# A change to a kernel

A Trainium2 kernel in Tile for eight cores. Each change is traced through the code before it is run; then its result is given, and at the end why.

## The inputs

From the reference program:

~~~python
kernel_name = 'mk_xattn_ffn_d1_seqx_r4_d366f7'
~~~

The reference program's inputs, by name, type and shape, before any split over the cores:

~~~text
x: bfloat16 [2, 1024, 256]
ctx_1024: bfloat16 [2, 77, 256]
L0_xattn_ln_m_g: bfloat16 [256]
L0_xattn_ln_m_b: bfloat16 [256]
L0_xattn_ln_l_g: bfloat16 [256]
L0_xattn_ln_l_b: bfloat16 [256]
L0_xattn_Wq: bfloat16 [256, 1024]
L0_xattn_Wkv: bfloat16 [256, 2048]
L0_xattn_Wout: bfloat16 [1024, 256]
L0_ffn_group_centroids: bfloat16 [8, 256]
L0_ffn_expert_centroids: bfloat16 [32, 256]
L0_ffn_bias: bfloat16 [32]
L0_ffn_wg: bfloat16 [32, 256, 512]
L0_ffn_wu: bfloat16 [32, 256, 512]
L0_ffn_wd: bfloat16 [32, 512, 256]
L0_ffn_sg: bfloat16 [256, 512]
L0_ffn_su: bfloat16 [256, 512]
L0_ffn_sd: bfloat16 [512, 256]
~~~

## The kernel

This version passes the check below.

~~~python
from concourse import mybir
import concourse.bass as bass
BF = mybir.dt.bfloat16
F16 = mybir.dt.float16
F32 = mybir.dt.float32
I32 = mybir.dt.int32
U32 = mybir.dt.uint32
ALU = mybir.AluOpType
ACT = mybir.ActivationFunctionType
AX = mybir.AxisListType
RG = [list(range(8))]
EPS = 1e-5
ALL = ("core_a", "core_b", "hbm")
NK = 1101
CAP = 320
def input_shard_spec():
    return {
        "x": (None, ALL, None),
        "L0_xattn_Wq": (None, ALL),
        "L0_ffn_wg": (ALL, None, None),
        "L0_ffn_wu": (ALL, None, None),
        "L0_ffn_wd": (ALL, None, None),
    }
def kernel(tc, ins, outs):
    nc = tc.nc
    out = outs[0]
    x = ins["x"]
    ctx = ins["ctx_1024"]
    PSUM = bass.MemoryType.PSUM
    with (
        tc.sbuf_pool(name="cst", bufs=1) as cst,
        tc.sbuf_pool(name="big", bufs=1) as big,
        tc.sbuf_pool(name="wk", bufs=3) as wk,
        tc.sbuf_pool(name="sm", bufs=4) as sm,
        tc.tile_pool(name="dr", bufs=1, space=bass.MemoryType.DRAM) as dr,
        tc.tile_pool(name="psS", bufs=2, space=PSUM) as psS,
        tc.tile_pool(name="psO", bufs=1, space=PSUM) as psO,
        tc.tile_pool(name="psM", bufs=2, space=PSUM) as psM,
    ):
        xs = big.tile([128, 2, 256], BF, name="xs")
        for b in range(2):
            (nc.sync, nc.scalar)[b].dma_start(out=xs[:, b, :], in_=x[b])
        pid = nc.sync.partition_id()
        xc = [big.tile([77, 256], BF, name=f"xc{b}") for b in range(2)]
        wq = big.tile([128, 2, 128], BF, name="wq")
        wk_ = big.tile([128, 2, 128], BF, name="wk_")
        wv = big.tile([128, 2, 128], BF, name="wv")
        wkv = ins["L0_xattn_Wkv"]
        gbb = cst.tile([128, 4, 2], BF, name="gbb")
        GB = ["ln_l_g", "ln_l_b", "ln_m_g", "ln_m_b"]
        for i in range(2):
            nc.scalar.dma_start(out=gbb[:, i, :], in_=ins["L0_xattn_" + GB[i]].rearrange("(c p) -> p c", p=128))
        nc.sync.dma_start(out=wk_[:], in_=wkv[:, bass.ds(pid * 128, 128)].rearrange("(c p) f -> p c f", p=128))
        nc.scalar.dma_start(out=wq[:], in_=ins["L0_xattn_Wq"].rearrange("(c p) f -> p c f", p=128))
        nc.sync.dma_start(out=wv[:], in_=wkv[:, bass.ds(pid * 128 + 1024, 128)].rearrange("(c p) f -> p c f", p=128))
        for b in range(2):
            nc.sync.dma_start(out=xc[b][:], in_=ctx[b])
        for i in range(2, 4):
            nc.sync.dma_start(out=gbb[:, i, :], in_=ins["L0_xattn_" + GB[i]].rearrange("(c p) -> p c", p=128))
        cen = cst.tile([40, 256], BF, name="cen")
        nc.sync.dma_start(out=cen[0:8, :], in_=ins["L0_ffn_group_centroids"][:, :])
        nc.sync.dma_start(out=cen[8:40, :], in_=ins["L0_ffn_expert_centroids"][:, :])
        biasb = cst.tile([128, 32], BF, name="biasb")
        nc.sync.dma_start(out=biasb[:], in_=ins["L0_ffn_bias"][:].unsqueeze(0).to_broadcast([128, 32]))
        wo = big.tile([128, 8, 256], BF, name="wo")
        sg = big.tile([128, 2, 512], BF, name="sg")
        su = big.tile([128, 2, 512], BF, name="su")
        sd = big.tile([128, 4, 256], BF, name="sd")
        wg = big.tile([128, 4, 2, 512], BF, name="wg")
        wu = big.tile([128, 4, 2, 512], BF, name="wu")
        wd = big.tile([128, 4, 4, 256], BF, name="wd")
        def bulk():
            loads = []
            loads.append(nc.sync.dma_start(out=wo[:], in_=ins["L0_xattn_Wout"].rearrange("(c p) f -> p c f", p=128)))
            loads.append(nc.sync.dma_start(out=sg[:], in_=ins["L0_ffn_sg"].rearrange("(c p) f -> p c f", p=128)))
            loads.append(nc.sync.dma_start(out=su[:], in_=ins["L0_ffn_su"].rearrange("(c p) f -> p c f", p=128)))
            loads.append(nc.sync.dma_start(out=sd[:], in_=ins["L0_ffn_sd"].rearrange("(c p) f -> p c f", p=128)))
            for e in range(4):
                loads.append(nc.sync.dma_start(out=wg[:, e], in_=ins["L0_ffn_wg"][e].rearrange("(c p) f -> p c f", p=128)))
                loads.append(nc.sync.dma_start(out=wu[:, e], in_=ins["L0_ffn_wu"][e].rearrange("(c p) f -> p c f", p=128)))
                loads.append(nc.sync.dma_start(out=wd[:, e], in_=ins["L0_ffn_wd"][e].rearrange("(c p) f -> p c f", p=128)))
            for d in loads:
                tc.add_manual_dep(d.ins, lead_end.ins.name, mybir.DependencyInfo(mybir.DependencyClass.Sync, mybir.DependencyReason.DATA), reason="behind the token exchange")
        warm = cst.tile([128, 512], BF, name="warm")
        nc.vector.memset(warm[:], 1.0)
        ones_b = warm[:, 0:128]
        onesf = cst.tile([128, 128], F32, name="onesf")
        nc.gpsimd.memset(onesf[:], 1.0)
        nhalf = cst.tile([128, 16], F32, name="nhalf")
        nc.vector.memset(nhalf[:], -0.5)
        idb = cst.tile([128, 128], BF, name="idb")
        nc.gpsimd.affine_select(out=idb[:], in_=ones_b, compare_op=ALU.is_equal, fill=0.0, base=0, pattern=[[-1, 128]], channel_multiplier=1)
        idf = cst.tile([128, 128], F32, name="idf")
        nc.gpsimd.affine_select(out=idf[:], in_=onesf[:], compare_op=ALU.is_equal, fill=0.0, base=0, pattern=[[-1, 128]], channel_multiplier=1)
        ut = cst.tile([128, 128], BF, name="ut")
        nc.gpsimd.affine_select(out=ut[:], in_=ones_b, compare_op=ALU.is_gt, fill=0.0, base=0, pattern=[[1, 128]], channel_multiplier=-1)
        actw = cst.tile([128, 1], F32, name="actw")
        nc.scalar.activation(out=actw[:], in_=nhalf[:, 0:1], func=ACT.Exp)
        tokf = cst.tile([128, 16], F32, name="tokf")
        iop = cst.tile([128, 320, 8], F16, name="iop")
        trash = cst.tile([128, 3], F32, name="trash")
        msk = cst.tile([128, 4, 8], F32, name="msk")
        val = [cst.tile([128, 4, 8, 3], F32, name=f"val{b}") for b in range(2)]
        part = dr.tile([2048 + 384, 256], BF, name="part")
        zt = big.tile([128, 2048], BF, name="zt")
        def iota_slots():
            nc.gpsimd.iota(iop[:], [[1, 320], [0, 8]], base=0, channel_multiplier=0, allow_small_or_imprecise_dtypes=True)
        def moe_consts():
            nc.gpsimd.iota(tokf[:], [[128, 16]], base=0, channel_multiplier=1, allow_small_or_imprecise_dtypes=True)
            nc.gpsimd.iota(trash[:], [[128, 3]], base=2048, channel_multiplier=1, allow_small_or_imprecise_dtypes=True)
            nc.gpsimd.memset(msk[:], 1.0)
            nc.gpsimd.memset(msk[:, :, 0:1], 0.0)
            for b in range(2):
                nc.gpsimd.memset(val[b][:], 1.0)
                for e in range(4):
                    nc.gpsimd.tensor_copy(val[b][:, e, :, 0], tokf[:, b * 8:b * 8 + 8])
        def zeros():
            nc.gpsimd.memset(zt[:], 0.0)
            for i in range(2):
                nc.sync.dma_start(out=part[i * 1024:(i + 1) * 1024, :].rearrange("(p a) f -> p (a f)", p=128), in_=zt[:])
            nc.sync.dma_start(out=part[2048:2432, :].rearrange("(p a) f -> p (a f)", p=128), in_=zt[:, 0:768])
        lt = [big.tile([128, 2, 128], BF, name=f"lt{b}") for b in range(2)]
        latT = [big.tile([128, 8, 2, 128], BF, name=f"latT{b}") for b in range(2)]
        oA = [big.tile([128, 8, 128], BF, name=f"oA{b}") for b in range(2)]
        xS = [big.tile([128, 8, 256], BF, name=f"xS{b}") for b in range(2)]
        gl = [big.tile([128, 8, 4], F32, name=f"gl{b}") for b in range(2)]
        gs = [big.tile([128, 8, 4], BF, name=f"gs{b}") for b in range(2)]
        ev = [big.tile([128, 8, 256], BF, name=f"ev{b}") for b in range(2)]
        fa = [big.tile([128, 8, 256], BF, name=f"fa{b}") for b in range(2)]
        landing = [t[:] for ts in (latT, oA, xS, gl, gs, ev, fa) for t in ts]
        meet = tc.collective(replica_groups=RG, shared_outs=landing, sems=len(landing))
        cc = meet.__enter__()
        slots_left = list(cc.sems)
        def xchg(dst, src, **kw):
            sem = slots_left.pop(0)
            inc = cc.remote_dma_broadcast_einops(dst, src, remote_sem=sem, **kw)
            cc.wait_inc(sem, inc, acquire=[dst])
        latC = [big.tile([128, 2, 77], BF, name=f"latC{b}") for b in range(2)]
        qTa = big.tile([128, 2048], BF, name="qTa")
        kTa = big.tile([128, 2 * NK], BF, name="kTa")
        vsa = big.tile([128, 2, 9, 2, 65], BF, name="vsa")
        qT = [qTa[:, b * 1024:b * 1024 + 1024] for b in range(2)]
        kT = [kTa[:, b * NK:b * NK + NK] for b in range(2)]
        vs = [vsa[:, b] for b in range(2)]
        for b in range(2):
            nc.gpsimd.memset(vs[b][:, :, :, 64:65], 1.0)
        gb = cst.tile([128, 4, 2], F32, name="gb")
        nc.vector.tensor_copy(gb[:, 0:2], gbb[:, 0:2])
        class Norm:
            def __init__(self, xsrc, nt, np_, c1, c0, tag):
                self.a = (xsrc, np_, c1, c0)
                self.st = sm.tile([128, 4, 6], F32, name="st" + tag)
                self.mv = sm.tile([128, 4, 2], F32, name="mv" + tag)
                self.vv = sm.tile([128, 4], F32, name="vv" + tag)
                self.rs = sm.tile([128, 4], F32, name="rs" + tag)
            def stat(self, *ts):
                xsrc, n, c1, c0 = self.a
                for t in ts:
                    nc.vector.bn_stats(out=self.st[:n, t], in_=xsrc(t))
            def rstd(self, t0, t1):
                xsrc, n, c1, c0 = self.a
                for t in range(t0, t1):
                    nc.vector.bn_aggr(out=self.mv[:n, t], in_=self.st[:n, t])
                nc.vector.tensor_scalar(out=self.vv[:n, t0:t1], in0=self.mv[:n, t0:t1, 1], scalar1=c1, scalar2=c0, op0=ALU.mult, op1=ALU.add)
                nc.gpsimd.tensor_tensor(out=self.rs[:n, t0:t1], in0=self.vv[:n, t0:t1], in1=nhalf[:n, t0:t1], op=ALU.pow)
            def zed(self, t):
                xsrc, n, c1, c0 = self.a
                z = wk.tile([128, 256], BF, name="z", bufs=6)
                nc.vector.tensor_scalar(out=z[:n], in0=xsrc(t), scalar1=self.mv[:n, t, 0:1], scalar2=self.rs[:n, t:t + 1], op0=ALU.subtract, op1=ALU.mult)
                return z
        def flip(pt, z, np_=128):
            for h in range(2):
                nc.tensor.transpose(pt[:, h, 0:np_], z[:np_, h * 128:(h + 1) * 128], idb[:np_, :np_])
        def aff(eng, dst, src, i0, h):
            if eng is nc.scalar:
                nc.scalar.activation(out=dst, in_=src, func=ACT.Identity, scale=gb[:, i0, h:h + 1], bias=gb[:, i0 + 1, h:h + 1])
            else:
                nc.vector.tensor_scalar(out=dst, in0=src, scalar1=gb[:, i0, h:h + 1], scalar2=gb[:, i0 + 1, h:h + 1], op0=ALU.mult, op1=ALU.add)
        def bank(tag):
            if tag == "pm":
                return psM.tile([128, 512], F32, name="pm", tag="pm")
            return psO.tile([128, 512], F32, name="pj", tag=tag)
        def qk_mm(b, w, g, tag="pm"):
            pp = bank(tag)
            for h in range(2):
                nc.tensor.matmul(pp[:], lhsT=w[:, h, :], rhs=latT[b][:, 4 * g:4 * g + 4, h, :], start=(h == 0), stop=(h == 1))
            return pp
        def q_cp(eng, b, g, pp):
            (nc.scalar.copy if eng is nc.scalar else nc.vector.tensor_copy)(out=qT[b][:, 512 * g:512 * g + 512], in_=pp[:])
        def k_cp(b, g, pp):
            return nc.vector.tensor_copy(kT[b][:, 512 * g:512 * g + 512], pp[:])
        def v_mm(b, g, tag="pm"):
            pv = bank(tag)
            for t in range(4):
                for h in range(2):
                    nc.tensor.matmul(pv[:, t * 128:(t + 1) * 128], lhsT=latT[b][:, g * 4 + t, h, :], rhs=wv[:, h, :], start=(h == 0), stop=(h == 1))
            return pv
        def v_cp(b, g, pv):
            nc.vector.tensor_copy(vs[b][:, g * 4:g * 4 + 4, :, 0:64], pv[:].rearrange("p (t h d) -> p t h d", t=4, h=2))
        def c_lat(b, z):
            pt = psM.tile([128, 2, 512], BF, name="pm", tag="pm")
            flip(pt, z, 77)
            for h in range(2):
                aff(nc.vector, latC[b][:, h, :], pt[:, h, 0:77], 2, h)
        def c_kv(b):
            pp = psM.tile([128, 512], F32, name="pm", tag="pm")
            for h in range(2):
                nc.tensor.matmul(pp[:, 256:333], lhsT=wk_[:, h, :], rhs=latC[b][:, h, :], start=(h == 0), stop=(h == 1))
            for h in range(2):
                nc.tensor.matmul(pp[:77, 0:128], lhsT=latC[b][:, h, :], rhs=wv[:, h, :], start=(h == 0), stop=(h == 1))
            nc.vector.tensor_copy(kT[b][:, 1024:NK], pp[:, 256:333])
            nc.vector.tensor_copy(vs[b][:77, 8, :, 0:64], pp[:77, 0:128].rearrange("p (h d) -> p h d", h=2))
        def warm_pe(n, pool=None):
            if pool is psS:
                fill = psS.tile([128, 2, 512], F32, name="ps")[:, 0, :]
            else:
                fill = psO.tile([128, 512], F32, name="fill", tag="po1")[:]
            for i in range(n):
                nc.tensor.matmul(fill, lhsT=warm[:, 0:128], rhs=warm[:], start=True, stop=True)
        nrm = [Norm(lambda t, b=b: xs[:, b, :], 1, 128, 1.0 + EPS, EPS * EPS, f"x{b}") for b in range(2)]
        nrc = Norm(lambda t: xc[t][:], 2, 77, 1.0, EPS, "c")
        def lead():
            for b in range(2):
                nrm[b].stat(0)
                nrm[b].rstd(0, 1)
            for b in range(2):
                z = nrm[b].zed(0)
                for h in range(2):
                    pt = psM.tile([128, 128], BF, name="pt", tag="pm") if h == 0 else psO.tile([128, 128], BF, name="pt", tag="po0")
                    nc.tensor.transpose(pt[:], z[:, h * 128:(h + 1) * 128], idb[:])
                    aff((nc.vector, nc.scalar)[h], lt[b][:, h, :], pt[:], 0, h)
                nrc.stat(b)
                warm_pe((2, 5)[b])
                xchg(latT[b][:], lt[b][:], repeat="R p h f -> S p R h f")
            nrc.rstd(0, 2)
            nc.vector.tensor_copy(gb[:, 2:4], gbb[:, 2:4])
            nc.gpsimd.memset(alt[:, 512:2048], 0.0)
            pq = qk_mm(0, wq, 0)
            pk = qk_mm(0, wk_, 0)
            pk1 = qk_mm(0, wk_, 1, "po0")
            q_cp(nc.scalar, 0, 0, pq)
            nc.vector.tensor_copy(kT[0][:, 0:128], pk[:, 0:128])
            nc.vector.tensor_copy(kT[0][:, 128:512], pk[:, 128:512])
            return k_cp(0, 1, pk1)
        def v_(b, g, tag="pm"):
            v_cp(b, g, v_mm(b, g, tag))
        def q_(b, g):
            q_cp(nc.vector, b, g, qk_mm(b, wq, g))
        def k_(b, g):
            k_cp(b, g, qk_mm(b, wk_, g))
        hb = cst.tile([128, 2], BF, name="hb")
        nc.gpsimd.memset(hb[:], 0.0)
        nc.gpsimd.memset(hb[0:64, 0:1], 1.0)
        nc.gpsimd.memset(hb[64:128, 1:2], 1.0)
        mx = cst.tile([128, 7], F32, name="mx")
        nc.gpsimd.memset(mx[:], 0.0)
        keep = cst.tile([128, 1], F32, name="keep")
        nc.gpsimd.memset(keep[:], 1.0)
        alt = big.tile([128, 2048], BF, name="alt")
        scr = big.tile([128, 2 * (NK + 1024)], BF, name="scr")
        flag = cst.tile([1, 1], I32, name="flag")
        SAFE = (8.0 * 60.0) ** 2
        def square(b, n, lo, hi, eng=nc.gpsimd):
            t = (kT, qT)[n][b]
            o = b * (NK + 1024) + n * NK
            eng.tensor_tensor(out=scr[:, o + lo:o + hi], in0=t[:, lo:hi], in1=t[:, lo:hi], op=ALU.mult)
        def norms(b, parts):
            pn = psM.tile([128, 17, 2], F32, name="pm", tag="pm")
            j = 0
            todo = []
            for n, t0, t1, col in parts:
                o = b * (NK + 1024) + n * NK
                rows = 77 if t0 == 8 else 128
                for t in range(t0, t1):
                    nc.tensor.matmul(pn[:rows, j + t - t0, :], lhsT=scr[:, o + t * 128:o + t * 128 + rows], rhs=hb[:], start=True, stop=True)
                todo.append((rows, j, j + t1 - t0, col))
                j += t1 - t0
            for rows, j0, j1, col in todo:
                nc.vector.tensor_reduce(out=mx[:rows, col:col + 1], in_=pn[:rows, j0:j1, :], axis=AX.XY, op=ALU.max)
        m1 = sm.tile([1, 7], F32, name="m1")
        m2 = sm.tile([1, 2], F32, name="m2")
        def verdict(part):
            if part == 0:
                nc.gpsimd.tensor_reduce(out=m1[:], in_=mx[:], axis=AX.C, op=ALU.max)
                return
            nc.vector.tensor_reduce(out=m2[:, 0:1], in_=m1[:, 0:4], axis=AX.X, op=ALU.max)
            nc.vector.tensor_reduce(out=m2[:, 1:2], in_=m1[:, 4:7], axis=AX.X, op=ALU.max)
            nc.vector.tensor_scalar(out=flag[:], in0=m2[:, 0:1], scalar1=m2[:, 1:2], scalar2=SAFE, op0=ALU.mult, op1=ALU.is_ge)
        def with_max():
            kc, qc = scr[:, 0:NK], scr[:, NK:NK + 512]
            wide = scr[:, NK + 513:NK + 513 + 2048].bitcast(F32)
            ex, mb = wide[:, 0:512], wide[:, 512:1024]
            vf = big.tile([128, 2, 9, 128], BF, name="vf")
            row = big.tile([1, 512], F32, name="row")
            rhl = big.tile([1, 2, 512], BF, name="rhl")
            oc = big.tile([128, 512], BF, name="oc")
            nc.vector.memset(vf[:], 1.0)
            def logits(h, c):
                nk = 128 if c < 8 else 77
                pf = psM.tile([128, 512], F32, name="pm", tag="pm")
                nc.tensor.matmul(pf[:nk], lhsT=kc[64 * h:64 * h + 64, c * 128:c * 128 + nk], rhs=qc[64 * h:64 * h + 64, :], start=True, stop=True)
                return nk, pf
            with tc.For_i(0, 4) as i:
                b = i // 2
                nc.vector.tensor_copy(kc, kTa[:, bass.ds(b * NK, NK)])
                nc.vector.tensor_copy(qc, qTa[:, bass.ds(i * 512, 512)])
                for h in range(2):
                    nc.vector.tensor_copy(vf[:, h, 0:8, 0:64].unsqueeze(1), vsa[:, bass.ds(b, 1), 0:8, h, 0:64])
                    nc.vector.tensor_copy(vf[:77, h, 8:9, 0:64].unsqueeze(1), vsa[:77, bass.ds(b, 1), 8:9, h, 0:64])
                for h in range(2):
                    for c in range(9):
                        nk, pf = logits(h, c)
                        if c == 0:
                            nc.vector.tensor_copy(ex, pf[:])
                        else:
                            nc.vector.tensor_tensor(out=ex[:nk], in0=pf[:nk], in1=ex[:nk], op=ALU.max)
                    nc.gpsimd.tensor_reduce(out=row[:], in_=ex, axis=AX.C, op=ALU.max)
                    nc.vector.tensor_copy(rhl[:, 0, :], row[:])
                    nc.vector.tensor_tensor(out=rhl[:, 1, :], in0=row[:], in1=rhl[:, 0, :], op=ALU.subtract)
                    pf = psM.tile([128, 512], F32, name="pm", tag="pm")
                    for j in range(2):
                        nc.tensor.matmul(pf[:], lhsT=ones_b[0:1, :], rhs=rhl[:, j, :], start=(j == 0), stop=(j == 1))
                    nc.vector.tensor_copy(mb, pf[:])
                    po = psO.tile([128, 512], F32, name="po", tag=f"po{h}")
                    for c in range(9):
                        nk, pf = logits(h, c)
                        nc.vector.tensor_tensor(out=ex[:nk], in0=pf[:nk], in1=mb[:nk], op=ALU.subtract)
                        pw = wk.tile([128, 512], BF, name="pw", bufs=1)
                        nc.scalar.activation(out=pw[:nk], in_=ex[:nk], func=ACT.Exp, scale=0.125)
                        nc.tensor.matmul(po[:], lhsT=vf[:nk, h, c, :], rhs=pw[:nk], start=(c == 0), stop=(c == 8))
                    nc.vector.reciprocal(out=mb[0:64], in_=po[64:128])
                    nc.vector.tensor_tensor(out=oc[64 * h:64 * h + 64], in0=po[0:64], in1=mb[0:64], op=ALU.mult)
                nc.vector.tensor_copy(alt[:, bass.ds(i * 512, 512)], oc[:])
            nc.vector.tensor_copy(oT[0][:, 0:512], alt[:, 0:512])
            nc.vector.memset(keep[:], 0.0)
            nc.vector.memset(ons[1][:], 0.0)
            nc.vector.memset(qT[1], 0.0)
            nc.vector.memset(pss[20][:], 0.0)
            for i in (18, 19):
                nc.vector.memset(pes[i][:], 1.0)
        oT = [big.tile([128, 1024], BF, name=f"oT{b}") for b in range(2)]
        pes = {}
        pos = {}
        ons = {}
        pss = {}
        def score(i):
            blk, c = divmod(i, 9)
            b, qb = divmod(blk, 2)
            nk = 128 if c < 8 else 77
            ps = psS.tile([128, 2, 512], F32, name="ps")
            for h in range(2):
                nc.tensor.matmul(ps[:nk, h, :], lhsT=kT[b][64 * h:64 * h + 64, c * 128:c * 128 + nk], rhs=qT[b][64 * h:64 * h + 64, qb * 512:(qb + 1) * 512], start=True, stop=True)
            pss[i] = ps
        def expo(i):
            nk = 128 if i % 9 < 8 else 77
            pe = wk.tile([128, 2, 512], BF, name="pe", bufs=5)
            nc.scalar.activation(out=pe[:nk], in_=pss[i][:nk], func=ACT.Exp, scale=0.125)
            pes[i] = pe
        last = {}
        def half(i, u):
            blk, c = divmod(i, 9)
            po, pe = pos[blk], pes[i]
            if last and last[0][0] != u and (c, u) != (0, 0):
                turn_ = nc.tensor.nop()
                for h in range(2):
                    tc.add_manual_dep(turn_.ins, last[h][1].ins.name, mybir.DependencyInfo(mybir.DependencyClass.Sync, mybir.DependencyReason.DATA), reason="one row tile at a time in a bank")
            for q in range(4):
                for h in range(2):
                    k0 = 64 * (h ^ u)
                    m = nc.tensor.matmul(po[h][:, q, :], lhsT=pe[k0:k0 + 64, h, q * 128:(q + 1) * 128], rhs=vs[blk // 2][k0:k0 + 64, c, h, :], start=(c == 0 and q == 0 and u == 0), stop=False, skip_group_check=True)
                    if q == 3:
                        last[h] = (u, m)
        def mix(i):
            blk, c = divmod(i, 9)
            b, qb = divmod(blk, 2)
            if c == 0:
                pos[blk] = [psO.tile([128, 4, 65], F32, name=f"po{h}") for h in range(2)]
            else:
                half(i - 1, c % 2)
                pes.pop(i - 1)
            if c < 8:
                half(i, c % 2)
                return
            po = pos[blk]
            pe = pes.pop(i)
            for h in range(2):
                for q in range(4):
                    nc.tensor.matmul(po[h][:, q, :], lhsT=pe[:77, h, q * 128:(q + 1) * 128], rhs=vs[b][:77, c, h, :], start=False, stop=True, skip_group_check=True)
            on = wk.tile([128, 4, 2, 64], BF, name="on")
            rc = sm.tile([128, 2, 4, 1], F32, name="rc")
            for h in range(2):
                nc.vector.reciprocal(out=rc[:, h], in_=po[h][:, :, 64:65])
            w = 2 if blk == 3 else 4
            for q in range(0, 4, w):
                for h in range(2):
                    nc.vector.tensor_tensor(out=on[:, q:q + w, h, :], in0=po[h][:, q:q + w, 0:64], in1=rc[:, h, q:q + w].to_broadcast([128, w, 64]), op=ALU.mult)
            ons[blk] = on
        def close(blk):
            b, qb = divmod(blk, 2)
            on = ons[blk]
            if blk == 3:
                for u in range(2):
                    pt = psM.tile([128, 256], BF, name="pm", tag="pm")
                    for q in range(2):
                        nc.tensor.transpose(pt[:, q * 128:(q + 1) * 128], on[:, 2 * u + q].rearrange("p h d -> p (h d)"), idb[:])
                    nc.vector.scalar_tensor_tensor(out=oT[1][:, 512 + u * 256:768 + u * 256], in0=pt[:], scalar=keep[:], in1=alt[:, 1536 + u * 256:1792 + u * 256], op0=ALU.mult, op1=ALU.add)
                return
            pt = psM.tile([128, 512], BF, name="pm", tag="pm")
            for q in range(4):
                nc.tensor.transpose(pt[:, q * 128:(q + 1) * 128], on[:, q].rearrange("p h d -> p (h d)"), idb[:])
            dst = oT[b][:, qb * 512:(qb + 1) * 512]
            if blk == 0:
                nc.vector.tensor_copy(dst, pt[:])
            else:
                nc.vector.scalar_tensor_tensor(out=dst, in0=pt[:], scalar=keep[:], in1=alt[:, blk * 512:blk * 512 + 512], op0=ALU.mult, op1=ALU.add)
        x1 = [big.tile([128, 256], F32, name=f"x1{b}") for b in range(2)]
        xfT = big.tile([128, 2, 256], BF, name="xfT")
        cT = cst.tile([128, 2, 40], F32, name="cT")
        xall = dr.tile([2048, 256], BF, name="xall")
        def centroids():
            cf = sm.tile([40, 256], F32, name="cf", bufs=1)
            cs = sm.tile([40, 1], F32, name="cs")
            cm = sm.tile([40, 1], F32, name="cm")
            cq = sm.tile([40, 256], F32, name="cq", bufs=1)
            nc.vector.tensor_copy(cf[:], cen[:])
            nc.vector.scalar_tensor_tensor(out=cq[:], in0=cf[:], scalar=1.0, in1=cf[:], op0=ALU.mult, op1=ALU.mult, accum_out=cs[:])
            nc.vector.tensor_reduce(out=cm[:], in_=cf[:], axis=AX.X, op=ALU.add)
            nc.vector.tensor_scalar(out=cs[:], in0=cs[:], scalar1=1e-24, scalar2=None, op0=ALU.max)
            nc.vector.tensor_scalar(out=cm[:], in0=cm[:], scalar1=1.0 / 256, scalar2=None, op0=ALU.mult)
            rc = sm.tile([40, 1], F32, name="crc")
            nc.gpsimd.tensor_tensor(out=rc[:], in0=cs[:], in1=nhalf[:40, 0:1], op=ALU.pow)
            yield
            nc.vector.tensor_scalar(out=cf[:], in0=cf[:], scalar1=cm[:], scalar2=rc[:], op0=ALU.subtract, op1=ALU.mult)
            yield
            pc = psM.tile([128, 2, 40], F32, name="pm", tag="pm")
            for h in range(2):
                nc.tensor.transpose(pc[:, h, :], cf[:, h * 128:(h + 1) * 128], idf[:40, :40])
            nc.vector.tensor_copy(cT[:], pc[:])
            yield
        def post(b):
            xchg(oA[b][:], oT[b][:], rearrange="R p (S f) -> S p R f")
            yield
            px = psM.tile([128, 256], F32, name="pm", tag="pm")
            for r in range(8):
                nc.tensor.matmul(px[:], lhsT=oA[b][:, r, :], rhs=wo[:, r, :], start=(r == 0), stop=(r == 7))
                if r == 3:
                    yield
            nc.vector.tensor_tensor(out=x1[b][:], in0=px[:], in1=xs[:, b, :], op=ALU.add)
            yield
            st = sm.tile([128, 6], F32, name="st1")
            mv = sm.tile([128, 2], F32, name="mv1")
            nc.vector.bn_stats(out=st[:], in_=x1[b][:])
            pt = psM.tile([128, 2, 128], F32, name="pm", tag="pm")
            for h in range(2):
                nc.tensor.transpose(pt[:, h, :], x1[b][:, h * 128:(h + 1) * 128], idf[:])
            nc.vector.bn_aggr(out=mv[:], in_=st[:])
            av = sm.tile([128, 3], F32, name="av")
            rn = sm.tile([128, 2], F32, name="rn")
            xT32 = sm.tile([128, 2, 128], F32, name="xT32", bufs=1)
            nc.vector.tensor_scalar(out=av[:, 2:3], in0=mv[:, 1:2], scalar1=1e-24, scalar2=1e-24 * EPS, op0=ALU.mult, op1=ALU.add)
            nc.vector.scalar_tensor_tensor(out=av[:, 1:2], in0=mv[:, 1:2], scalar=256.0, in1=av[:, 2:3], op0=ALU.mult, op1=ALU.max)
            nc.gpsimd.tensor_tensor(out=rn[:, 1:2], in0=av[:, 1:2], in1=nhalf[:, 0:1], op=ALU.pow)
            if b == 0:
                nc.vector.tensor_copy(xT32[:], pt[:])
            else:
                nc.scalar.copy(out=xT32[:], in_=pt[:])
            nc.vector.tensor_scalar(out=av[:, 0:1], in0=mv[:, 1:2], scalar1=EPS, scalar2=None, op0=ALU.add)
            nc.gpsimd.tensor_tensor(out=rn[:, 0:1], in0=av[:, 0:1], in1=nhalf[:, 0:1], op=ALU.pow)
            yield
            psc = psM.tile([128, 40], F32, name="pm", tag="pm")
            for h in range(2):
                nc.tensor.matmul(psc[:], lhsT=xT32[:, h, :], rhs=cT[:, h, :], start=(h == 0), stop=(h == 1))
            g8 = sm.tile([128, 8], F32, name="g8")
            nc.vector.max(out=g8[:], in_=psc[:, 0:8])
            pn = sm.tile([128, 8, 1], F32, name="pn")
            nc.vector.tensor_scalar(out=pn[:, :, 0], in0=psc[:, 0:8], scalar1=g8[:, 3:4], scalar2=-1e9, op0=ALU.is_lt, op1=ALU.mult)
            es = sm.tile([128, 8, 4], F32, name="es", bufs=2)
            ef = es[:].rearrange("p g e -> p (g e)")
            nc.vector.scalar_tensor_tensor(out=ef, in0=psc[:, 8:40], scalar=rn[:, 1:2], in1=biasb[:], op0=ALU.mult, op1=ALU.add)
            nc.vector.tensor_tensor(out=es[:], in0=es[:], in1=pn[:].to_broadcast([128, 8, 4]), op=ALU.add)
            m8 = sm.tile([128, 8], F32, name="m8")
            nc.vector.max(out=m8[:], in_=ef)
            sl32 = sm.tile([128, 32], BF, name="sl32", bufs=2)
            nc.vector.tensor_scalar(out=sl32[:], in0=ef, scalar1=m8[:, 3:4], scalar2=None, op0=ALU.is_ge)
            xchg(gs[b][:], sl32[:], rearrange="R p (S f) -> S p R f")
            yield
            dd = sm.tile([128, 32], F32, name="dd", bufs=2)
            nc.vector.tensor_scalar(out=dd[:], in0=ef, scalar1=m8[:, 0:1], scalar2=-69.0, op0=ALU.subtract, op1=ALU.max)
            xb = sm.tile([128, 256], BF, name="xb", bufs=2)
            nc.vector.tensor_scalar(out=xb[:], in0=x1[b][:], scalar1=mv[:, 0:1], scalar2=rn[:, 0:1], op0=ALU.subtract, op1=ALU.mult)
            xchg(xS[b][:], xb[:], repeat="R p f -> S p R f")
            nc.sync.dma_start(out=xall[b * 1024:(b + 1) * 1024, :].rearrange("(c p) f -> p c f", p=128), in_=xS[b][:])
            yield
            ptb = psM.tile([128, 2, 128], BF, name="pm", tag="pm")
            for h in range(2):
                nc.tensor.transpose(ptb[:, h, :], xb[:, h * 128:(h + 1) * 128], idb[:])
            yield
            ee = sm.tile([128, 32], F32, name="ee", bufs=2)
            nc.scalar.activation(out=ee[:], in_=dd[:], func=ACT.Exp)
            nc.vector.tensor_copy(xfT[:, :, b * 128:(b + 1) * 128], ptb[:])
            ssum = sm.tile([128, 1], F32, name="ssum")
            gu = sm.tile([128, 32], F32, name="gu", bufs=2)
            nc.vector.scalar_tensor_tensor(out=gu[:], in0=ef, scalar=m8[:, 3:4], in1=ee[:], op0=ALU.is_ge, op1=ALU.mult, accum_out=ssum[:])
            gt = sm.tile([128, 32], F32, name="gt", bufs=2)
            nc.vector.reciprocal(out=ssum[:], in_=ssum[:])
            nc.vector.tensor_scalar(out=gt[:], in0=gu[:], scalar1=ssum[:], scalar2=None, op0=ALU.mult)
            xchg(gl[b][:], gt[:], rearrange="R p (S f) -> S p R f")
            yield
        sel = [big.tile([128, 4, 8], BF, name=f"sel{b}") for b in range(2)]
        tot = big.tile([128, 4, 1], BF, name="tot")
        pos16 = [big.tile([128, 4, 8], F16, name=f"pos16{b}") for b in range(2)]
        lof = [big.tile([128, 4, 8], F16, name=f"lof{b}") for b in range(2)]
        hif = [big.tile([128, 4, 8, 1], F32, name=f"hif{b}") for b in range(2)]
        def slots(b):
            inc = big.tile([128, 4, 8], F32, name=f"inc{b}")
            exc = big.tile([128, 4, 8], BF, name=f"exc{b}")
            pen = big.tile([128, 4, 8], F32, name=f"pen{b}")
            posi = big.tile([128, 4, 8], I32, name=f"posi{b}")
            loi = big.tile([128, 4, 8], I32, name=f"loi{b}")
            hii = big.tile([128, 4, 8], I32, name=f"hii{b}")
            nc.vector.tensor_scalar(out=sel[b][:], in0=gs[b][:].rearrange("p r e -> p e r"), scalar1=0.5, scalar2=None, op0=ALU.is_gt)
            nc.vector.tensor_tensor_scan(out=inc[:].rearrange("p e c -> p (e c)"), data0=msk[:].rearrange("p e c -> p (e c)"), data1=sel[b][:].rearrange("p e c -> p (e c)"), initial=0.0, op0=ALU.mult, op1=ALU.add)
            nc.vector.tensor_tensor(out=exc[:], in0=inc[:], in1=sel[b][:], op=ALU.subtract)
            if b == 0:
                nc.vector.tensor_copy(tot[:], inc[:, :, 7:8])
            nc.vector.tensor_scalar(out=pen[:], in0=sel[b][:], scalar1=-4096.0, scalar2=4096.0, op0=ALU.mult, op1=ALU.add)
            pp = psM.tile([128, 4, 8], F32, name="pm", tag="pm")
            nc.tensor.matmul(pp[:], lhsT=ut[:], rhs=sel[b][:], start=True, stop=False)
            if b == 1:
                nc.tensor.matmul(pp[:], lhsT=ones_b, rhs=tot[:].to_broadcast([128, 4, 8]), start=False, stop=False)
            nc.tensor.matmul(pp[:], lhsT=ones_b, rhs=exc[:], start=False, stop=True)
            nc.vector.tensor_tensor(out=pos16[b][:], in0=pp[:], in1=pen[:], op=ALU.add)
            nc.vector.tensor_tensor(out=posi[:], in0=pp[:], in1=pen[:], op=ALU.add)
            yield
            nc.vector.tensor_scalar(out=loi[:], in0=posi[:], scalar1=127, scalar2=None, op0=ALU.bitwise_and)
            nc.vector.tensor_scalar(out=hii[:], in0=posi[:], scalar1=7, scalar2=None, op0=ALU.logical_shift_right)
            nc.vector.tensor_copy(lof[b][:], loi[:])
            nc.vector.tensor_copy(hif[b][:, :, :, 0], hii[:])
            nc.vector.tensor_copy(val[b][:, :, :, 1], gl[b][:].rearrange("p r e -> p e r"))
            yield
        def onehot(b, c0, c1):
            oh = wk.tile([128, 320, c1 - c0], F16, name="oh", tag=f"oh{c1 - c0}", bufs=2)
            nc.vector.tensor_tensor(out=oh[:], in0=iop[:, :, 0:c1 - c0], in1=pos16[b][:, 0, c0:c1].unsqueeze(1).to_broadcast([128, 320, c1 - c0]), op=ALU.is_equal)
            return oh
        def pick(xg0, oh, b, c0, c1):
            for h in range(2):
                for c in range(c0, c1):
                    nc.tensor.matmul(xg0[h][:], lhsT=xS[b][:, c, h * 128:(h + 1) * 128], rhs=oh[:, :, c - c0], start=(b == 0 and c == 0), stop=(b == 1 and c == 7))
        gidx = big.tile([128, 4, 3], I32, name="gidx")
        tr = big.tile([128, 4, 3], F32, name="tr")
        sidx = big.tile([128, 4, 3], I32, name="sidx")
        inf = big.tile([128, 4, 3, 3], F32, name="inf")
        xg = [None] + [big.tile([128, 3, 256], BF, name=f"xg{e}") for e in range(1, 4)]
        NS = (128, 128, 64)
        oab = {}
        def idx_hot(e, b):
            oa = wk.tile([128, 128, 8], F16, name="oa", bufs=4)
            ob = wk.tile([128, 8, 3, 3], F16, name="ob", bufs=4)
            nc.vector.tensor_tensor(out=oa[:], in0=iop[:, 0:128, :], in1=lof[b][:, e, :].unsqueeze(1).to_broadcast([128, 128, 8]), op=ALU.is_equal)
            for j in range(3):
                nc.vector.scalar_tensor_tensor(out=ob[:, :, j, :], in0=hif[b][:, e].to_broadcast([128, 8, 3]), scalar=float(j), in1=val[b][:, e], op0=ALU.is_equal, op1=ALU.mult)
            oab[e, b] = oa, ob
        def idx_mm(pi, e, b, first=False):
            oa, ob = oab[e, b]
            for c in range(8):
                nc.tensor.matmul(pi[:, e], lhsT=oa[:, :, c], rhs=ob[:, c], start=(first and c == 0), stop=(b == 1 and c == 7), skip_group_check=True)
        def idx_gather(pi, e):
            nc.vector.tensor_copy(gidx[:, e], pi[:, e, :, 0])
            for j in range(3):
                n = NS[j]
                nc.gpsimd.indirect_dma_start(out=xg[e][:n, j, :], out_offset=None, in_=xall[:], in_offset=bass.IndirectOffsetOnAxis(ap=gidx[:n, e, j:j + 1].bitcast(U32), axis=0))
        def idx_out(pi, e, n=1):
            ex = slice(e, e + n)
            nc.vector.tensor_copy(inf[:, ex], pi[:, ex])
            nc.vector.scalar_tensor_tensor(out=tr[:, ex], in0=inf[:, ex, :, 2], scalar=0.0, in1=trash[:].unsqueeze(1).to_broadcast([128, n, 3]), op0=ALU.is_equal, op1=ALU.mult)
            nc.vector.tensor_tensor(out=sidx[:, ex], in0=tr[:, ex], in1=inf[:, ex, :, 0], op=ALU.add)
        xgT = {}
        hT = {}
        def up_mm(w0, w1, rhs, n, hc):
            pg = psS.tile([128, 2, 512], F32, name="ps")
            for i, w in enumerate((w0, w1)):
                for h in range(2):
                    nc.tensor.matmul(pg[:, i, 0:n], lhsT=w[:, h, hc * 128:(hc + 1) * 128], rhs=rhs[:, h, :], start=(h == 0), stop=(h == 1))
            return pg
        def up_act(pg, n, out, hc):
            sl = wk.tile([128, 320], BF, name="sl")
            nc.scalar.activation(out=sl[:, 0:n], in_=pg[:, 0, 0:n], func=ACT.Silu)
            return lambda eng=nc.vector: eng.tensor_tensor(out=out[:, hc, :], in0=sl[:, 0:n], in1=pg[:, 1, 0:n], op=ALU.mult)
        def up_pool(pg, n, out, hc):
            sl = wk.tile([128, 256], BF, name="slp", bufs=2)
            uu = wk.tile([128, 256], F32, name="uu", bufs=1)
            nc.scalar.activation(out=sl[:, 0:n], in_=pg[:, 0, 0:n], func=ACT.Silu)
            nc.scalar.copy(out=uu[:, 0:n], in_=pg[:, 1, 0:n])
            nc.gpsimd.tensor_tensor(out=out[:, hc, :], in0=sl[:, 0:n], in1=uu[:, 0:n], op=ALU.mult)
        def up(w0, w1, rhs, n, out, hc):
            return up_act(up_mm(w0, w1, rhs, n, hc), n, out, hc)
        def up_banks(w0, w1, rhs, n, out, hc):
            pgs = [psO.tile([128, 512], F32, name="pg0", tag="po0"), psM.tile([128, 512], F32, name="pg1", tag="pm")]
            for pg, w in zip(pgs, (w0, w1)):
                for h in range(2):
                    nc.tensor.matmul(pg[:, 0:n], lhsT=w[:, h, hc * 128:(hc + 1) * 128], rhs=rhs[:, h, :], start=(h == 0), stop=(h == 1))
            sl = wk.tile([128, 320], BF, name="sl")
            nc.scalar.activation(out=sl[:, 0:n], in_=pgs[0][:, 0:n], func=ACT.Silu)
            return lambda: nc.vector.tensor_tensor(out=out[:, hc, :], in0=sl[:, 0:n], in1=pgs[1][:, 0:n], op=ALU.mult)
        def new_expert(e):
            xgT[e] = wk.tile([128, 2, 320], BF, name="xgT", bufs=2)
            hT[e] = wk.tile([128, 4, 320], BF, name="hT", bufs=2)
        def turn(e):
            new_expert(e)
            ptx = psM.tile([128, 2, 320], BF, name="pm", tag="pm")
            for j in range(3):
                n = NS[j]
                for h in range(2):
                    nc.tensor.transpose(ptx[:, h, j * 128:j * 128 + n], xg[e][:n, j, h * 128:(h + 1) * 128], idb[:n, :n])
            nc.vector.tensor_copy(xgT[e][:], ptx[:])
        def upe(e, hc):
            up(wg[:, e], wu[:, e], xgT[e], 320, hT[e], hc)()
        def up_pair(e, hc, c0, c1):
            n = c1 - c0
            pg = psS.tile([128, 2, 512], F32, name="ps")
            for i, w in enumerate((wg[:, e], wu[:, e])):
                for k in range(2):
                    for h in range(2):
                        nc.tensor.matmul(pg[:, i, k * n:(k + 1) * n], lhsT=w[:, h, (hc + k) * 128:(hc + k + 1) * 128], rhs=xgT[e][:, h, c0:c1], start=(h == 0), stop=(h == 1))
            sl = wk.tile([128, 384], BF, name="sl2", bufs=2)
            nc.scalar.activation(out=sl[:, 0:2 * n], in_=pg[:, 0, 0:2 * n], func=ACT.Silu)
            nc.vector.tensor_tensor(out=hT[e][:, hc:hc + 2, c0:c1], in0=sl[:, 0:2 * n].rearrange("p (k n) -> p k n", k=2), in1=pg[:, 1, 0:2 * n].rearrange("p (k n) -> p k n", k=2), op=ALU.mult)
        sent = {e: [] for e in range(4)}
        def down(e, *js):
            for j in js:
                n = NS[j]
                tag = (("pm", "po0", "pm"), ("po1", "pm", "po1"), ("po1", "pm", "po1"), ("po0", "po1", "pm"))[e][j]
                pyy = (psM if tag == "pm" else psO).tile([128, 256], F32, name="pyy", tag=tag)
                for hc in range(4):
                    nc.tensor.matmul(pyy[:n], lhsT=hT[e][:, hc, j * 128:j * 128 + n], rhs=wd[:, e, hc, :], start=(hc == 0), stop=(hc == 3))
                yb = wk.tile([128, 256], BF, name="yb", bufs=6)
                nc.scalar.activation(out=yb[:n], in_=pyy[:n], func=ACT.Copy, scale=inf[:n, e, j, 1:2])
                d = nc.gpsimd.indirect_dma_start(out=part[:], out_offset=bass.IndirectOffsetOnAxis(ap=sidx[:n, e, j:j + 1].bitcast(U32), axis=0), in_=yb[:n], in_offset=None, compute_op=ALU.add)
                for p in sent[e]:
                    tc.declare_no_dep(d.ins, p.ins, reason="rows of one expert are distinct")
                sent[e].append(d)
        LAG = 2
        q0 = post(0)
        q1 = post(1)
        ce = centroids()
        s0 = slots(0)
        s1 = slots(1)
        def step(gen, n=1):
            for _ in range(n):
                next(gen, None)
        ET = mybir.EngineType
        ENG = [ET.PE, ET.Activation, ET.DVE, ET.Pool]
        order = tc.manual_schedule(engines={ET.PE, ET.Activation, ET.DVE, ET.Pool})
        order.__enter__()
        warm_pe(7)
        lead_end = lead()
        bulk()
        K, Q = 0, 1
        zc = []
        plan = {
            0: [lambda: zc.extend(nrc.zed(b) for b in range(2)), zeros, iota_slots, lambda: square(0, K, 0, 512), lambda: square(0, K, 512, 1024), lambda: square(0, Q, 0, 512)],
            1: [lambda: v_(0, 0, "po1")],
            2: [lambda: c_lat(0, zc[0]), lambda: c_lat(1, zc[1])],
            3: [lambda: v_(0, 1)],
            5: [lambda: c_kv(0), lambda: c_kv(1), lambda: square(0, K, 1024, NK), lambda: square(1, K, 1024, NK)],
            6: [lambda: q_(0, 1), moe_consts, lambda: square(0, Q, 512, 1024)],
            7: [lambda: k_(1, 0), lambda: square(1, K, 0, 512)],
            9: [lambda: q_(1, 0), lambda: square(1, Q, 0, 512)],
            10: [lambda: k_(1, 1), lambda: square(1, K, 512, 1024)],
            12: [lambda: close(0)],
            13: [lambda: q_(1, 1), lambda: square(1, Q, 512, 1024, nc.vector)],
            15: [lambda: norms(0, [(K, 0, 8, 0), (K, 8, 9, 2), (Q, 0, 8, 4)]), lambda: norms(1, [(K, 0, 8, 1), (K, 8, 9, 3), (Q, 0, 4, 5), (Q, 4, 8, 6)]), lambda: verdict(0)],
            16: [lambda: verdict(1)],
            17: [lambda: v_(1, 0)],
            20: [lambda: close(1), lambda: step(q0)],
            21: [lambda: step(ce)],
            22: [lambda: v_(1, 1)],
            23: [lambda: step(ce)],
            24: [lambda: step(q0), lambda: step(ce)],
            25: [lambda: step(q0)],
            26: [lambda: step(q0)],
            28: [lambda: step(q0)],
            29: [lambda: step(q0)],
            30: [lambda: close(2), lambda: step(q0)],
            31: [lambda: step(q0)],
            33: [lambda: step(s0)],
            34: [lambda: step(s0)],
        }
        early = {}
        for i in range(36 + LAG):
            if i < 36:
                score(i)
            if i == 20:
                unsafe = nc.values_load(flag[0:1, 0:1], min_val=0, max_val=1, skip_runtime_bounds_check_because="the result of a comparison")
                with tc.If(unsafe > 0, preferred_fallthrough_block=False):
                    with_max()
            if i < 36:
                expo(i)
            for f in early.get(i, ()):
                f()
            if i >= LAG:
                mix(i - LAG)
            for f in plan.get(i, ()):
                f()
            if i == 36:
                oh0 = onehot(0, 0, 8)
        shT = big.tile([128, 4, 256], BF, name="shT")
        def fill(n):
            f = psS.tile([128, 2, 512], F32, name="ps")
            for i in range(n):
                nc.tensor.matmul(f[:, 0, :], lhsT=warm[:, 0:128], rhs=warm[:], start=True, stop=True)
        def upx(e, hc):
            return up(wg[:, e], wu[:, e], xgT[e], 320, hT[e], hc)
        fill(3)
        close(3)
        step(q1)
        for e in (1, 2, 0):
            idx_hot(e, 0)
        xg0 = [psO.tile([128, 320], F32, name="xg0a", tag="po0"), psM.tile([128, 320], F32, name="xg0b", tag="pm")]
        pick(xg0, oh0[:, :, 0:5], 0, 0, 5)
        step(q1)
        step(q1)
        pick(xg0, oh0[:, :, 5:7], 0, 5, 7)
        step(q1)
        idx_hot(3, 0)
        pi = psO.tile([128, 4, 3, 3], F32, name="pi", tag="po1")
        idx_mm(pi, 1, 0, True)
        pick(xg0, oh0[:, :, 7:8], 0, 7, 8)
        step(q1)
        idx_mm(pi, 2, 0)
        idx_mm(pi, 0, 0)
        fill(3)
        step(q1)
        step(q1)
        step(q1)
        pg = [up_mm(sg, su, xfT, 256, hc) for hc in range(2)]
        for hc in range(2):
            up_pool(pg[hc], 256, shT, hc)
        step(s1)
        oh1 = [onehot(1, 4 * u, 4 * u + 4) for u in range(2)]
        idx_mm(pi, 3, 0)
        up_pool(up_mm(sg, su, xfT, 256, 2), 256, shT, 2)
        for u in range(2):
            pick(xg0, oh1[u], 1, 4 * u, 4 * u + 4)
        step(s1)
        idx_hot(1, 1)
        idx_mm(pi, 1, 1)
        idx_hot(2, 1)
        new_expert(0)
        for h in range(2):
            nc.scalar.copy(out=xgT[0][:, h], in_=xg0[h][:])
        idx_gather(pi, 1)
        h0 = upx(0, 0)
        idx_mm(pi, 2, 1)
        idx_hot(0, 1)
        h1 = upx(0, 1)
        idx_gather(pi, 2)
        h0()
        idx_mm(pi, 0, 1)
        h2 = up_banks(wg[:, 0], wu[:, 0], xgT[0], 320, hT[0], 2)
        h1()
        h3 = upx(0, 3)
        idx_out(pi, 0)
        h2()
        h3()
        down(0, 0)
        idx_hot(3, 1)
        turn(1)
        down(0, 1)
        idx_out(pi, 1, 2)
        upe(1, 0)
        down(0, 2)
        upe(1, 1)
        idx_mm(pi, 3, 1)
        idx_gather(pi, 3)
        idx_out(pi, 3)
        upe(1, 2)
        turn(2)
        upe(1, 3)
        up_banks(sg, su, xfT, 256, shT, 3)()
        upe(2, 0)
        down(1, 0)
        upe(2, 1)
        down(1, 1)
        upe(2, 2)
        down(1, 2)
        turn(3)
        upe(2, 3)
        up_pair(3, 0, 0, 128)
        down(2, 0)
        up_pair(3, 2, 0, 128)
        down(2, 1, 2)
        up_pair(3, 0, 128, 320)
        up_pair(3, 2, 128, 320)
        down(3, 0, 1, 2)
        for b in range(2):
            xchg(ev[b][:], part[b * 1024:(b + 1) * 1024, :], rearrange="R (S p) f -> S p R f", sizes=dict(p=128))
        pys = [psO.tile([128, 256], F32, name="py", tag=f"po{b}") for b in range(2)]
        for b in range(2):
            for hc in range(4):
                nc.tensor.matmul(pys[b][:], lhsT=shT[:, hc, b * 128:(b + 1) * 128], rhs=sd[:, hc, :], start=(hc == 0), stop=False)
        warm_pe(16, psS)
        for b in range(2):
            for r in range(8):
                nc.tensor.matmul(pys[b][:], lhsT=idb[:], rhs=ev[b][:, r], start=False, stop=(r == 7))
            fin = wk.tile([128, 256], BF, name="fin")
            nc.vector.tensor_tensor(out=fin[:], in0=pys[b][:], in1=x1[b][:], op=ALU.add)
            xchg(fa[b][:], fin[:], repeat="R p f -> S p R f")
            nc.sync.dma_start(out=out[b].rearrange("(r p) f -> p r f", p=128), in_=fa[b][:])
        meet.__exit__(None, None, None)
        order.__exit__(None, None, None)
~~~

## The check

Each version is built for the chip and then run in the instruction-level simulator with its race detector on. The run must end, and the outputs must be finite and agree with the reference within bounds. A version can fail by a data race, a semaphore race, a deadlock, NaN or inf, wrong values, a read of memory that it has not written, or a refusal by the build. The simulator fills memory that was never written with NaN and refuses most reads of bytes that still belong to an earlier tile. Tile gives a tile its slot at its first write; tiles of one tag take their slots in the order in which the code first writes them, while other ready work may be reordered; a deadlock over slots is found when the kernel is built.

## Change 1, to the kernel above

~~~diff
--- before.py
+++ after.py
@@ -524,6 +524,7 @@
             if b == 0:
                 nc.vector.tensor_copy(tot[:], inc[:, :, 7:8])
             nc.vector.tensor_scalar(out=pen[:], in0=sel[b][:], scalar1=-4096.0, scalar2=4096.0, op0=ALU.mult, op1=ALU.add)
+            yield
             pp = psM.tile([128, 4, 8], F32, name="pm", tag="pm")
             nc.tensor.matmul(pp[:], lhsT=ut[:], rhs=sel[b][:], start=True, stop=False)
             if b == 1:
@@ -677,12 +678,12 @@
             22: [lambda: v_(1, 1)],
             23: [lambda: step(ce)],
             24: [lambda: step(q0), lambda: step(ce)],
-            25: [lambda: step(q0)],
             26: [lambda: step(q0)],
             28: [lambda: step(q0)],
             29: [lambda: step(q0)],
-            30: [lambda: close(2), lambda: step(q0)],
+            30: [lambda: close(2)],
             31: [lambda: step(q0)],
+            32: [lambda: step(q0), lambda: step(s0)],
             33: [lambda: step(s0)],
             34: [lambda: step(s0)],
         }
@@ -736,7 +737,7 @@
         pg = [up_mm(sg, su, xfT, 256, hc) for hc in range(2)]
         for hc in range(2):
             up_pool(pg[hc], 256, shT, hc)
-        step(s1)
+        step(s1, 2)
         oh1 = [onehot(1, 4 * u, 4 * u + 4) for u in range(2)]
         idx_mm(pi, 3, 0)
         up_pool(up_mm(sg, su, xfT, 256, 2), 256, shT, 2)
~~~

### Trace

1. The diff, in order.
 - `slots` gains a `yield` after `pen`, before the `pp` tile (tag "pm").
 - Plan entry 25, `step(q0)`, is removed.
 - Entry 30 keeps `close(2)` and loses `step(q0)`.
 - A new entry 32 holds `step(q0)` and `step(s0)`. Entries 33 and 34 stay at one `step(s0)` each.
 - `step(s1)` before `oh1` becomes `step(s1, 2)`.
 No shape, dtype, pool size or semaphore number is edited. What moves is which generator segment runs at which trip.

2. Does `slots` still run to its end? It now has three segments: sel/scan/exc/tot/pen; `pp` matmuls plus `pos16` and `posi`; then `loi` through the `val` copy. For s0, trips 32, 33 and 34 give three calls. For s1, `step(s1, 2)` plus the later `step(s1)` give three. `pos16[0]` is written at trip 33, and `oh0 = onehot(0, 0, 8)` is issued at i == 36. `pos16[1]` is written inside `step(s1, 2)`, before `oh1`. `lof[1]` and `val[1]` come in the third call, before `idx_hot(1, 1)`. This part is whole.

3. Locals across the new yield: `inc`, `exc` and `pen` come from the "big" pool with bufs=1 and distinct names, so holding them over a yield takes no rotating slot. `pp` is allocated after the yield, so no "pm" slot is held across it. `tot` is written in s0's first segment and read in s1's second. This closes.

4. Does `post(0)` still run to its end? Its segments, by yield:
 (1) `xchg(oA...)`;
 (2) matmuls r = 0..3;
 (3) matmuls r = 4..7 and `x1`;
 (4) statistics, `rn`, `xT32`;
 (5) scores, `sl32`, `xchg(gs...)`;
 (6) `dd`, `xb`, `xchg(xS...)`, the `xall` store;
 (7) `ptb` transposes;
 (8) `ee`, the `xfT` copy, `gu`, `gt`, `xchg(gl...)`.
 That is eight.

5. Calls of `step(q0)` before the change: trips 20, 24, 25, 26, 28, 29, 30, 31, which is eight. After it: 20, 24, 26, 28, 29, 31, 32, which is seven. Two were removed and one added. `step` defaults to n=1 and each entry is one lambda.

6. Is the eighth call made elsewhere? After the loop the straight-line code calls `step(q1)` and `step(s1)` only; `q0` appears nowhere after the plan. By hand: trip 20 runs segment 1, 24 runs 2, 26 runs 3, 28 runs 4, 29 runs 5, 31 runs 6, 32 runs 7. Segment 8 of `post(0)` is never traced.

7. Order of the segments that do run: `gs[0]` is exchanged at trip 29 and read by s0 at trip 32. Centroids finish at trip 24, before the scores at 29. `xS[0]` and `xall` rows 0..1023 are issued at trip 31, ahead of `pick` and the gathers. These hold.

8. What segment 8 alone writes: `xfT[:, :, 0:128]` and the landing tile `gl[0]`. The other writer of `xfT` is q1 with b = 1, covering columns 128:256. `gl[0]`'s only writer is `xchg(gl[b][:], gt[:], ...)` with b = 0; no memset touches it.

9. Who reads them? At trip 34, s0's third segment issues `nc.vector.tensor_copy(val[b][:, :, :, 1], gl[b][:].rearrange("p r e -> p e r"))` with b = 0. All 32 values per partition come from bytes that no instruction writes. Later `up_mm(sg, su, xfT, 256, hc)` streams all 256 columns, of which 0..127 are unwritten.

10. Could a wait stall instead? The `wait_inc` for `gl[0]` sits in the same unissued `xchg`, so no wait is left without its increment. All cores run the same code and pop `slots_left` in the same order, so the remaining exchanges agree on semaphores. Thirteen of the fourteen are used; how the collective's exit treats the spare is not printed.

11. Would the stale values vanish downstream? `ob` multiplies `val` by the `hif` equality, and NaN times zero stays NaN, so `inf` and the `part` rows would be tainted. The shared-expert half reaches `pys[0]` as well. Nothing masks it.

12. Weighing: the s0/s1 split is consistent, but `post(0)` is one call short on every schedule. The first consequence is the read of the never-written `gl[0]`, followed by the read of the unwritten half of `xfT`. The forecast is a failure by an unwritten read; NaN would be the next symptom if that read itself were let through.

Verdict before the run: it reads memory that it has not written, or goes out of bounds (chance of passing: 2 in 100).

### Result

The version read memory that it had not written, or went out of bounds.

~~~text
concourse.bass_interp.WorkerFailure: Worker process crashed during simulation: 3 (exit code 1), 4 (exit code 1), 5 (exit code 1), 6 (exit code 1), 8 (exit code 1)
Worker 3 raised RuntimeError: Attempt to read data for sbuf tensor gl0_179 (id: 44) accessed memory that's uninitialized
(The other workers' errors are in this exception's `raised`, and on stderr.)
~~~

## Trying a fix

Steps 5 to 9 hold the fault: the `gl0_179` that worker 3 names is `gl[0]`, whose only writer is the eighth segment of `post(0)`. The plan needs one more `step(q0)` before trip 34. Trip 33 offers it with both removals kept and one q0 segment a trip.

~~~diff
--- before.py
+++ after.py
@@ -685,5 +685,5 @@
             31: [lambda: step(q0)],
             32: [lambda: step(q0), lambda: step(s0)],
-            33: [lambda: step(s0)],
+            33: [lambda: step(q0), lambda: step(s0)],
             34: [lambda: step(s0)],
         }
~~~

Calls of `step(q0)` become eight, so `gl[0]` and columns 0 to 127 of `xfT` are written before trip 34 and `up_mm` read them. The "pm" tile `ptb` now lives from trip 32 to 33, and `pp` takes the second of the two slots. The vector queue waits at trip 34 for a send that trip 33 already issued, so no cycle appears. The remaining risk is a second fault that the early crash hid. Chance of passing: 93 in 100.

The patched version passed the check.

The run confirms that eight calls of `step(q0)`, the eighth at trip 33, pass the check; the patched version was not run on a chip. The patch cures the fault, keeps both removals and adds no ordering beyond the missing segment's own. Against the kernel before the change it gives up two trips of distance: the `gl[0]` exchange is now issued one trip before the read, where it was three. `32: [lambda: step(q0, 2), lambda: step(s0)]` would also make eight calls before the read, but it was not run.

## Why change 1 failed

The rule is the code's: a segment of a generator is traced only if some `next` reaches it, and `next(gen, None)` in `step` says nothing when a call is missing. Before the change the eighth call on `q0` came at trip 31, three trips ahead of the read at trip 34. With the `xchg` untraced there is no `cc.wait_inc` for that buffer either, so nothing held the copy. A chip would be harmed too: the gates in `gl[0]` and half of the shared expert's input would be whatever SBUF held.

The trace in hindsight. Steps 5 and 6 decided it, with step 9 naming the read that failed; the segment count of step 4, the s0 and s1 calls of step 2 and the thirteen of fourteen semaphores of step 10 hold on a recount. The second unwritten read, `xfT[:, :, 0:128]`, was not seen in a run, since the message stops at `gl0`; the patched version does not have it, as its eighth call writes those columns. On step 10's spare semaphore, the end of the kernel waits for announced counts, and none would be announced on it. Step 11's spread of NaN was not run.

To carry over. When a change moves or removes `step` calls of a generator, or adds a `yield` to it, count the generator's segments against all calls on it, and check that each segment is traced before the first read of what it writes.
